# A change to a kernel

A Trainium2 kernel in Tile. Each change is traced through the code before it is run; then its result is given, and at the end why.

## The inputs

From the reference program:

~~~python
kernel_name = 'mk_flamingo_gated_d2_seqx_r8_10b4d6'
~~~

The reference program's inputs, by name, type and shape:

~~~text
x: float32 [4, 256, 256]
ctx_1024: float32 [4, 1601, 128]
mask_BxS2_bf1: bool [4, 1601]
g_xattn: float32 [2]
g_ffn: float32 [2]
L0_xattn_Wq: float32 [256, 256]
L0_xattn_bq: float32 [256]
L0_xattn_Wk: float32 [128, 256]
L0_xattn_bk: float32 [256]
L0_xattn_Wv: float32 [128, 256]
L0_xattn_bv: float32 [256]
L0_xattn_Wkv_dca: float32 [128, 512]
L0_xattn_bkv_dca: float32 [512]
L0_xattn_qn_w: float32 [16]
L0_xattn_qn_b: float32 [16]
L0_xattn_kn_w: float32 [16]
L0_xattn_kn_b: float32 [16]
L0_xattn_kn_dca_w: float32 [16]
L0_xattn_kn_dca_b: float32 [16]
L0_xattn_Wo: float32 [256, 256]
L0_xattn_bo: float32 [256]
L0_ffn_sw1: float32 [128, 256]
L0_ffn_swg: float32 [128, 256]
L0_ffn_sw2: float32 [256, 128]
L0_ffn_rw1: float32 [16, 128, 64]
L0_ffn_rwg: float32 [16, 128, 64]
L0_ffn_rw2: float32 [16, 64, 128]
L0_ffn_Wg: float32 [16, 256]
L0_ffn_Wdown: float32 [64, 256]
L0_ffn_Wup: float32 [256, 64]
L0_ffn_biases: float32 [16]
L1_xattn_Wq: float32 [256, 2048]
L1_xattn_Wk: float32 [128, 1024]
L1_xattn_Wv: float32 [128, 1024]
L1_xattn_Wo: float32 [2048, 256]
L1_ffn_W_up: float32 [1024, 256]
L1_ffn_W_gate: float32 [1024, 256]
L1_ffn_W_down: float32 [256, 1024]
~~~

## The kernel

This version passes the check below. Parts that the changes do not touch are left out, as marked.

~~~python
import math
from contextlib import ExitStack
import concourse.bass as bass
import concourse.tile as tile
from concourse import mybir
from concourse._compat import with_exitstack
from concourse.masks import make_identity
F32 = mybir.dt.float32
BF16 = mybir.dt.bfloat16
I32 = mybir.dt.int32
U8 = mybir.dt.uint8
AF = mybir.ActivationFunctionType
ALU = mybir.AluOpType
AX = mybir.AxisListType
PSUM = bass.MemoryType.PSUM
# ... lines 16 to 18 left out
P = 128
B, S, D = 4, 256, 256
NT = B * S // P
# ... lines 22 to 26 left out
NKT = (S2 + P - 1) // P
TAIL = S2 % P
TMAIN = TAIL - DCA
H = 16
# ... lines 31 to 46 left out
def tile_gated_cross_blocks(ctx: ExitStack, tc: tile.TileContext, a: dict, out: bass.AP):
    nc = tc.nc
    base = ctx.enter_context(tc.tile_pool(name="base", bufs=1))
# ... lines 50 to 52 left out
    for t in range(NT):
        xs.append(base.tile([P, D], F32, name=f"x{t}"))
    def load_x(t):
        nc.sync.dma_start(out=xs[t], in_=a["x"][t * P : (t + 1) * P, :])
    xnT = [base.tile([P, DC, S], F32, name=f"xnT{b}") for b in range(B)]
    ident = base.tile([P, P], F32, name="ident")
    make_identity(nc, ident)
    ident_bf = base.tile([P, P], BF16, name="ident_bf")
    nc.vector.tensor_copy(ident_bf, ident)
    ones = base.tile([P, P], F32, name="ones")
    nc.gpsimd.memset(ones, 1.0)
    nhalf = base.tile([P, 4 * H], F32, name="nhalf")
    nc.gpsimd.memset(nhalf, -0.5)
    gate = base.tile([P, 4], F32, name="gate")
    def load_gates():
        for i, n in enumerate(("g_xattn", "g_ffn")):
# ... lines 69 to 81 left out
    def layernorm_T(b, pst, tag="ps_t"):
        for _ in layernorm_steps(b, pst, tag):
            pass
    def layernorm_steps(b, pst, tag="ps_t"):
        mv = small.tile([P, QT, 2], F32, name="ln_mv")
        for i in range(QT):
            st = small.tile([P, 6], F32, name="ln_st")
            nc.vector.bn_stats(st, xs[b * QT + i])
            nc.vector.bn_aggr(mv[:, i, :], st)
        rstd = small.tile([P, QT], F32, name="ln_rstd")
        nc.vector.tensor_scalar_add(rstd, mv[:, :, 1], 1e-5)
        nc.gpsimd.tensor_tensor(rstd, rstd, nhalf[:, :QT], ALU.pow)
        yield
        xns = [lnp.tile([P, D], F32, name="xn") for i in range(QT)]
        for i, xn in enumerate(xns):
            nc.vector.tensor_scalar(
                xn, xs[b * QT + i], mv[:, i, 0:1], rstd[:, i : i + 1], ALU.subtract, ALU.mult
            )
        yield
        for i, xn in enumerate(xns):
            pt = pst.tile([P, 512], F32, name=tag)
            for c in range(DC):
                nc.tensor.transpose(pt[:, c * P : (c + 1) * P], xn[:, c * P : (c + 1) * P], ident)
            nc.scalar.copy(
                xnT[b][:, :, i * P : (i + 1) * P],
                pt[:, : DC * P].rearrange("p (c t) -> p c t", c=DC),
            )
            yield
# ... lines 110 to 117 left out
    def load_feed_forward(space):
        at = 0
        def carve(rows, *shape):
            nonlocal at
            n = math.prod(shape)
            t = space[:rows, at : at + n]
            at += n
            names = "xyz"[: len(shape)]
            return t if len(shape) == 1 else t.rearrange(
                f"p ({' '.join(names)}) -> p {' '.join(names)}", **dict(zip(names, shape))
# ... lines 128 to 134 left out
        for i, n in enumerate(("rw1T", "rwgT")):
# ... lines 136 to 149 left out
    def select_steps():
        nc.gpsimd.memset(fw["sel"], 0.0)
        yield
        for k in range(PARTS):
            nc.gpsimd.affine_select(
                out=fw["sel"], in_=fw["sel"], pattern=[[-1, E], [0, P]], compare_op=ALU.not_equal, fill=1.0, base=-k * E,
# ... lines 156 to 158 left out
    NS, HS, RW, W, NP = H // 4, 4, 64, 32, 3
    VW = HD0 + 1
    KPAD = NKT * P
# ... lines 162 to 164 left out
    with ExitStack() as ph:
# ... lines 166 to 168 left out
        hp = ph.enter_context(tc.tile_pool(name="l0h", bufs=2))
        qp = ph.enter_context(tc.tile_pool(name="l0q", bufs=2))
        ps_s = ph.enter_context(tc.tile_pool(name="l0ps_s", bufs=3, space=PSUM))
        ps_o = ph.enter_context(tc.tile_pool(name="l0ps_o", bufs=1, space=PSUM))
        ps_m = ph.enter_context(tc.tile_pool(name="l0ps_m", bufs=1, space=PSUM))
        groups = [[0, 1, 2], [3, 4, 5], [6, 7, 8], [9, 10, 11], [12]]
        GN = 3
        def load_group(b, gi):
            k0 = groups[gi][0] * P
            n = min(GN * P, NMAIN - k0)
            t = fix.tile([P, GN * P], F32, name="ctxg", bufs=4)
            nc.sync.dma_start(out=t[:, :n], in_=a["ctxT"][:, b, k0 : k0 + n])
            return t
        wkv = wp.tile([P, 2 * D], F32, name="wkv")
        bkv = wp.tile([P, 2 * D], F32, name="bkv")
        nc.sync.dma_start(out=wkv[:, :D], in_=a["L0_xattn_Wk"])
        nc.sync.dma_start(out=wkv[:, D:], in_=a["L0_xattn_Wv"])
        fetched = {(0, 0): load_group(0, 0)}
        for t in range(QT):
            load_x(t)
        nc.sync.dma_start(out=bkv[:, :D], in_=a["L0_xattn_bk"].partition_broadcast(P))
        nc.sync.dma_start(out=bkv[:, D:], in_=a["L0_xattn_bv"].partition_broadcast(P))
        fetched[0, 1] = load_group(0, 1)
        wq = load(wp, "wq0", [P, DC, D], a["L0_xattn_Wq"].rearrange("(c p) n -> p c n", p=P))
        bq = bcast_row(wp, "L0_xattn_bq", D)
        fetched.update({(0, gi): load_group(0, gi) for gi in range(2, 4)})
        hn = {n: bcast_row(wp, f"L0_xattn_{n}", HD0) for n in ("qn_w", "qn_b", "kn_w", "kn_b", "kn_dca_w", "kn_dca_b")}
        early = ph.enter_context(ExitStack())
        lp = early.enter_context(tc.tile_pool(name="l0last", bufs=1))
        NB = B * DCA
        cd = lp.tile([P, NB], F32, name="cd")
        nc.sync.dma_start(out=cd.rearrange("p (b k) -> p b k", b=B), in_=a["ctxT"][:, :, NMAIN:])
        wdca = load(lp, "wdca", [P, 2 * D], a["Wkv_dca"])
        bdca = bcast_row(lp, "bkv_dca", 2 * D)
        load_gates()
        wo = load(wp, "wo0", [P, DC, D], a["L0_xattn_Wo"].rearrange("(c p) n -> p c n", p=P))
        bo = bcast_row(wp, "L0_xattn_bo", D)
        for t in range(QT, NT):
            load_x(t)
        kTs = [t.bitcast(BF16).rearrange("p (c k) -> p c k", c=H // 2) for t in kTs_f]
        vps = [fix.tile([P, NKT, H * VW + W - VW], F32, name=f"vp{i}") for i in range(2)]
        kps = [fix.tile([P, GN, H, RW], BF16, name=f"kp{i}") for i in range(2)]
        kp_last = fix.tile([P, 1, H, RW], BF16, name="kp_last")
        qps = [fix.tile([P, NP, QT, HS, RW], BF16, name=f"qp{i}") for i in range(2)]
        nc.gpsimd.memset(kp_last, 0.0)
        for t, n in ((kps[0], P), (kps[1], P), (kp_last, TMAIN)):
            nc.gpsimd.memset(t[:n, :, :, NP * HD0 :], 0.0)
            nc.gpsimd.memset(t[:n, :, :, NP * HD0 : NP * HD0 + 1], 1.0)
        for t in qps:
            nc.gpsimd.memset(t[:, :, :, :, NP * HD0 :].rearrange("p n i h e -> p (n i h) e"), 0.0)
        def center(t3):
            g = t3.shape[1]
            sm = small.tile([P, 2 * H], F32, name="cen", bufs=2)
            nc.vector.reduce_sum(sm[:, :g], t3, axis=AX.X)
            nc.vector.tensor_scalar_mul(sm[:, :g], sm[:, :g], 1.0 / HD0)
            nc.vector.tensor_tensor(t3, t3, bc_last(sm[:, :g], HD0), ALU.subtract)
        for t in (wkv, bkv):
            center(t.rearrange("p (h e) -> p h e", e=2 * HD0)[:, :, :HD0])
        def zero_padding():
            for t in vps:
                nc.gpsimd.memset(t[:, : NKT - 1, H * VW :], 0.0)
                nc.gpsimd.memset(t[:, NKT - 1], 0.0)
                ones_col = t[:, :, : H * VW].rearrange("p t (h e) -> p t h e", e=VW)[:, :, :, HD0]
                nc.gpsimd.memset(ones_col[:, : NKT - 1], 1.0)
                nc.gpsimd.memset(ones_col[:TMAIN, NKT - 1], 1.0)
            nc.gpsimd.memset(kTs[0][:, :, NMAIN:], 0.0)
        def split(dsts, src, eng, first_eng=None):
            def first():
                nc.scalar.copy(dsts[0], src)
                (first_eng or eng).tensor_tensor(src, src, dsts[0], ALU.subtract)
            def second():
# ... lines 240 to 254 stand in the diff
            def square():
                nc.scalar.activation(sq[:n, :g], src, AF.Square)
# ... lines 257 to 263 stand in the diff
        bmask = wp.tile([P, HG], F32, name="bmask")
        kdb = [wp.tile([P, DC, HG, DCA], F32, name=f"kdb{b}") for b in range(B)]
        vdb = [wp.tile([P, DC, HG, HD0], F32, name=f"vdb{b}") for b in range(B)]
        def prepare_last():
            nc.gpsimd.memset(bmask, 1.0)
            nc.gpsimd.affine_select(
                out=bmask, in_=bmask, pattern=[[-HD0, HG]], compare_op=ALU.is_ge, fill=0.0, base=0, channel_multiplier=1
            )
            nc.gpsimd.affine_select(
                out=bmask, in_=bmask, pattern=[[HD0, HG]], compare_op=ALU.is_ge, fill=0.0, base=HD0 - 1, channel_multiplier=-1
            )
            rep = lp.tile([NB, B, HG, DCA], F32, name="rep", bufs=1)
            for b in range(B):
                nc.gpsimd.tensor_copy(
                    rep[:, b], ident[:NB, b * DCA : (b + 1) * DCA].unsqueeze(1).to_broadcast([NB, HG, DCA])
                )
            pm = ps_m.tile([P, 512], F32, name="ps_m")
            nc.tensor.matmul(pm[:NB], lhsT=cd, rhs=wdca, start=True, stop=True)
            kd = lp.tile([P, H, HD0], F32, name="kd", bufs=1)
            vd = lp.tile([P, H, HD0], F32, name="vd", bufs=1)
            ph3, bd3, bm3 = (x.rearrange("p (h e) -> p h e", e=2 * HD0) for x in (pm[:NB], bdca[:NB], bkv[:NB]))
            nc.vector.tensor_tensor(kd[:NB], ph3[:, :, :HD0], bd3[:, :, :HD0], ALU.add)
            nc.vector.tensor_tensor(vd[:NB], ph3[:, :, HD0:], bd3[:, :, HD0:], ALU.add)
            nc.gpsimd.tensor_tensor(vd[:NB], vd[:NB], bm3[:, :, HD0:], ALU.add)
            center_n = small.tile([P, H], F32, name="cen_d", bufs=1)
            nc.vector.reduce_sum(center_n[:NB], kd[:NB], axis=AX.X)
            nc.vector.tensor_scalar_mul(center_n[:NB], center_n[:NB], 1.0 / HD0)
            nc.vector.tensor_tensor(kd[:NB], kd[:NB], bc_last(center_n[:NB], HD0), ALU.subtract)
            sqd = lp.tile([P, H, HD0], F32, name="sqd", bufs=1)
            nc.scalar.activation(sqd[:NB], kd[:NB], AF.Square)
            nc.vector.reduce_sum(v0[:NB, (NKT + QT) * H :], sqd[:NB], axis=AX.X)
            yield
            nc.gpsimd.tensor_tensor(kd[:NB], kd[:NB], bc_last(v0[:NB, (NKT + QT) * H :], HD0), ALU.mult)
            nc.gpsimd.tensor_tensor(kd[:NB], kd[:NB], bc_mid(hn["kn_dca_w"][:NB], H), ALU.mult)
            nc.gpsimd.tensor_tensor(kd[:NB], kd[:NB], bc_mid(hn["kn_dca_b"][:NB], H), ALU.add)
            yield
            pt = ps_m.tile([P, 512], F32, name="ps_m")
            for c in range(DC):
                nc.tensor.transpose(
                    pt[:, c * NB : (c + 1) * NB],
                    kd[:NB, c * HG : (c + 1) * HG, :].rearrange("p h d -> p (h d)"),
                    ident[:NB, :NB],
                )
            kdT = lp.tile([P, DC, NB], F32, name="kdT", bufs=1)
            nc.scalar.copy(kdT.rearrange("p c t -> p (c t)"), pt[:, : DC * NB])
            for b in range(B):
                for c in range(DC):
                    nc.gpsimd.tensor_tensor(
                        kdb[b][:, c], bc_mid(kdT[:, c, b * DCA : (b + 1) * DCA], HG), bc_last(bmask, DCA), ALU.mult
                    )
            yield
            for b in range(0, B, 2):
                pv = ps_m.tile([P, 512], F32, name="ps_m")
                for k in range(2):
                    nc.tensor.matmul(
                        pv[:, k * D : (k + 1) * D],
                        lhsT=rep[:, b + k].rearrange("p h k -> p (h k)"),
                        rhs=vd[:NB].rearrange("p h d -> p (h d)"),
                        start=True,
                        stop=True,
                    )
                for k in range(2):
                    for c in range(DC):
                        nc.vector.tensor_tensor(
                            vdb[b + k][:, c],
                            pv[:, k * D + c * P : k * D + (c + 1) * P].rearrange("p (h d) -> p h d", d=HD0),
                            bc_last(bmask, HD0),
                            ALU.mult,
                        )
                yield
        def key_project(b, gi, ctxg, kns, i):
            t = groups[gi][i]
            n = P if t < NKT - 1 else TMAIN
            if i == 0:
                kns[gi] = hp.tile([P, GN * H, HD0], F32, name="kn")
            pm = ps_m.tile([P, 512], F32, name="ps_m")
            nc.tensor.matmul(pm[:n], lhsT=ctxg[:, i * P : i * P + n], rhs=wkv, start=True, stop=True)
            p3, b3 = (x.rearrange("p (h e) -> p h e", e=2 * HD0) for x in (pm[:n], bkv[:n]))
            nc.vector.tensor_tensor(kns[gi][:n, i * H : (i + 1) * H], p3[:, :, :HD0], b3[:, :, :HD0], ALU.add)
            nc.scalar.copy(
                vps[b % 2][:n, t, : H * VW].rearrange("p (h e) -> p h e", e=VW)[:, :, :HD0], p3[:, :, HD0:]
            )
        def first_pair(t0, kn):
            pm = ps_s.tile([P, 2, 512], F32, name="ps_s")
            m, n = (2, P) if t0 < NKT - 1 else (1, TMAIN)
            for k in range(m):
                gi, i = divmod(t0 + k, GN)
                nc.tensor.matmul(
                    pm[:n, k], lhsT=fetched[0, gi][:, i * P : i * P + n], rhs=wkv, start=True, stop=True
# ... lines 353 to 355 left out
            nc.vector.tensor_tensor(
# ... lines 357 to 359 left out
                ALU.add,
# ... lines 361 to 364 left out
        def parts_of(gi):
            return kp_last if gi == len(groups) - 1 else kps[gi % 2]
        def key_parts(gi, kns):
            g = groups[gi]
            n = P if g[0] < NKT - 1 else TMAIN
            src = kns[gi][:n, : len(g) * H]
            kf = parts_of(gi)[:n, : len(g)].rearrange("p i h e -> p (i h) e")
# ... lines 372 to 374 left out
        def key_turn(b, gi):
            for i, t in enumerate(groups[gi]):
                n = P if t < NKT - 1 else (TMAIN + 15) // 16 * 16
                nc.sync.dma_start_transpose(
                    out=kTs[b % 2][:, :, t * P : t * P + n],
                    in_=parts_of(gi)[:n, i].rearrange("p h e -> p (h e)"),
                )
# ... lines 382 to 385 left out
        def query_project(b, i):
            pm = ps_m.tile([P, 512], F32, name="ps_m")
            for c in range(DC):
                nc.tensor.matmul(
                    pm[:, :D], lhsT=xnT[b][:, c, i * P : (i + 1) * P], rhs=wq[:, c, :], start=c == 0, stop=c == DC - 1
                )
            nc.vector.tensor_tensor(qraw[:, i].rearrange("p h d -> p (h d)"), pm[:, :D], bq, ALU.add)
        def query_parts(b):
            q3 = qraw.rearrange("p i h d -> p (i h) d")
            kb = hp.tile([P, GN * H, HD0], F32, name="kb", bufs=1)[:, : QT * H]
            def affine():
                nc.vector.tensor_tensor(q3, q3, bc_mid(hn["qn_w"], QT * H), ALU.mult)
                nc.vector.tensor_tensor(q3, q3, bc_mid(hn["qn_b"], QT * H), ALU.add)
            def fold():
                nc.vector.tensor_tensor(kb, q3, bc_mid(hn["kn_b"], QT * H), ALU.mult)
                nc.vector.reduce_sum(qcs[b % 2].rearrange("p i h -> p (i h)"), kb, axis=AX.X)
                nc.vector.tensor_tensor(kb, q3, bc_mid(hn["kn_w"], QT * H), ALU.mult)
            return (
                scale_heads(q3, P, QT * H)
                + [affine, fold]
                + split([qns[b % 2][:, j].rearrange("p i h e -> p (i h) e") for j in range(NP)], kb, nc.vector)
            )
        def last_tokens(b):
            qn = qraw
            for i in range(QT):
                pt = ps_m.tile([P, 512], F32, name="ps_m")
# ... lines 412 to 418 left out
                pm = ps_m.tile([P, 512], F32, name="ps_m")
# ... lines 420 to 438 left out
                nc.vector.tensor_tensor(pd, pd, bc_last(sm, DCA), ALU.mult)
                yield
                pt = ps_m.tile([P, 512], F32, name="ps_m")
# ... lines 442 to 448 left out
                pm = ps_m.tile([P, 512], F32, name="ps_m")
# ... lines 450 to 459 left out
        def stage_queries(b, s):
            qt = qps[s % 2]
            nc.gpsimd.memset(qt[:, :, :, :, NP * HD0].rearrange("p n i h -> p (n i) h"), 0.0)
            for j in range(NP):
                for i in range(QT):
                    nc.gpsimd.tensor_copy(
                        qt[:, j, i, :, : NP * HD0].rearrange("p h (n d) -> p h n d", d=HD0),
                        qns[b % 2][:, j, i, s * HS : (s + 1) * HS].unsqueeze(2).to_broadcast([P, HS, NP, HD0]),
                    )
        turned = {}
        def turn_queries(key, s):
            t = turned[key] = qp.tile([P, NP, QT, 2, P], BF16, name="qTs", bufs=4)
            nc.sync.dma_start_transpose(
                out=t.rearrange("p n i r q -> p (n i r) q"), in_=qps[s % 2].rearrange("p n i h e -> p (n i h e)")
            )
        CHUNKS = [(0, GN * P), (GN * P, GN * P), (2 * GN * P, GN * P), (3 * GN * P, NMAIN - 3 * GN * P)]
        greatest_of = {}
        def greatest_tile(u, n, i, r):
# ... lines 478 to 481 left out
            c0, w = CHUNKS[n]
            ps = ps_s.tile([P, 2, 512], F32, name="ps_s")
            for j in range(NP):
                for k in range(2):
                    rows = slice(k * RW, (k + 1) * RW)
                    nc.tensor.matmul(
                        ps[:, k, :w],
                        lhsT=qT[rows, j, i, r, :],
                        rhs=kT[rows, 2 * s + r, c0 : c0 + w],
# ... lines 491 to 495 left out
        def shift(u):
# ... lines 497 to 501 left out
            nc.vector.tensor_tensor(mx, mx, qc, ALU.add)
# ... lines 503 to 507 left out
        PAIRS = [(j, min(2, NKT - j)) for j in range(0, NKT, 2)]
        TILES = [(j, nj, r) for j, nj in PAIRS for r in (0, 2)]
# ... lines 510 to 520 left out
                            ps[:, k, jj * S : (jj + 1) * S].rearrange("p (i q) -> p i q", i=QT),
                            lhsT=kT[rows, 2 * s + r // 2, (j + jj) * P : (j + jj + 1) * P],
                            rhs=qT[rows, n, :, r // 2, :],
                            start=n == 0,
                            stop=n == NP - 1,
                        )
            e = ep.tile([P, 2, 512], F32, name="e")
            nc.scalar.activation(e[:, :, : nj * S], ps[:, :, : nj * S], AF.Exp)
            made[u, j, r] = e
        summed = {}
        def weigh(u, j, nj):
            b, s = slabs[u]
            if j == 0:
                summed[u] = ps_o.tile([P, 512], F32, name="ps_o")
            for jj in range(nj):
                for r in (0, 2):
                    for k in range(2):
                        h = s * HS + r + k
                        nc.tensor.matmul(
                            summed[u][(r + k) * W : (r + k + 1) * W, :S],
                            lhsT=vps[b % 2][:, j + jj, h * VW : h * VW + W],
                            rhs=made[u, j, r][:, k, jj * S : (jj + 1) * S],
                            start=j + jj == 0,
                            stop=j + jj == NKT - 1,
                        )
            for r in (0, 2):
                del made[u, j, r]
        def finish(u):
            b, s = slabs[u]
            oT = qp.tile([P, S], F32, name="oT", bufs=1)
            def take():
                nc.scalar.copy(oT, summed.pop(u)[:, :S])
            def norm():
                pt = ps_m.tile([P, 512], F32, name="ps_m")
                for i in range(QT):
                    nc.tensor.transpose(pt[:, i * P : (i + 1) * P], oT[:, i * P : (i + 1) * P], ident)
                for i in range(QT):
                    o3 = pt[:, i * P : (i + 1) * P].rearrange("p (h e) -> p h e", e=W)
                    rs = small.tile([P, HS], F32, name="rs0")
                    nc.vector.reciprocal(rs, o3[:, :, HD0])
                    on = qp.tile([P, HS, HD0], F32, name="on")
                    nc.vector.tensor_tensor(on, o3[:, :, :HD0], bc_last(rs, HD0), ALU.mult)
                    dst = aos[b % 2][i][:, s * HS * HD0 : (s + 1) * HS * HD0].rearrange("p (h d) -> p h d", d=HD0)
                    nc.gpsimd.tensor_tensor(dst, dst, on, ALU.add)
            steps = {0: [take], 2: [norm]}
            if s == NS - 1:
                aoT = {}
                def turn(i):
                    pt = ps_m.tile([P, 512], F32, name="ps_m")
                    for c in range(DC):
                        nc.tensor.transpose(pt[:, c * P : (c + 1) * P], aos[b % 2][i][:, c * P : (c + 1) * P], ident)
                    aoT[i] = qp.tile([P, DC, P], F32, name="aoT0")
                    nc.scalar.copy(aoT[i].rearrange("p c t -> p (c t)"), pt[:, : DC * P])
                def out_project(i):
                    t = b * QT + i
                    pm = ps_m.tile([P, 512], F32, name="ps_m")
                    for c in range(DC):
                        nc.tensor.matmul(pm[:, :D], lhsT=aoT[i][:, c, :], rhs=wo[:, c, :], start=c == 0, stop=c == DC - 1)
                    y = qp.tile([P, D], F32, name="y0", bufs=1)
                    nc.vector.tensor_tensor(y, pm[:, :D], bo, ALU.add)
                    nc.vector.scalar_tensor_tensor(xs[t], y, gate[:, 0:1], xs[t], ALU.mult, ALU.add)
                for i in range(QT):
                    steps[4 + i] = [lambda i=i: turn(i)]
                    steps[6 + i] = [lambda i=i: out_project(i)]
            return steps
        slabs = [(b, s) for b in range(B) for s in range(NS)]
# ... lines 587 to 607 stand in the diff
        def iterate(plan, at, it, count, stride=1):
            place(plan, at, [lambda: next(it, None)] * count, stride)
        nk0, ns0 = NKT * H * HD0, (NKT - 2 * GN) * H * HD0
        kn0 = kTs_f[1][:, :nk0].rearrange("p (g e) -> p g e", e=HD0)
        sq0 = kTs_f[1][:, nk0 : nk0 + ns0].rearrange("p (g e) -> p g e", e=HD0)
        v0 = lp.tile([P, (NKT + QT + 1) * H], F32, name="v0")
        nc.gpsimd.memset(v0, 1.0)
# ... lines 615 to 621 stand in the diff
                nc.scalar.activation(sq0[:n, (lo - t0) * H : (hi - t0) * H], kn0[:n, lo * H : hi * H], AF.Square)
            yield
            for n, lo, hi in todo:
                nc.vector.reduce_sum(v0[:n, lo * H : hi * H], sq0[:n, (lo - t0) * H : (hi - t0) * H], axis=AX.X)
            yield
        def parts(gi, first_eng):
            g = groups[gi]
            n = P if g[0] < NKT - 1 else TMAIN
            cols = slice(g[0] * H, (g[-1] + 1) * H)
            src = kn0[:n, cols]
            nc.gpsimd.tensor_tensor(src, src, bc_last(v0[:n, cols], HD0), ALU.mult)
            kf = parts_of(gi)[:n, : len(g)].rearrange("p i h e -> p (i h) e")
            for step in split([kf[:, :, j * HD0 : (j + 1) * HD0] for j in range(NP)], src, nc.gpsimd, first_eng):
                step()
            key_turn(0, gi)
        kv3 = [x.rearrange("p (h e) -> p h e", e=2 * HD0)[:, :, :HD0] for x in (wkv, bkv)]
        q3 = qraw.rearrange("p i h d -> p (i h) d")
        qcol = NKT * H
        last = prepare_last()
        ln0 = layernorm_steps(0, ps_m, "ps_m")
        center(kv3[0])
        next(ln0)
        center(kv3[1])
        first_pair(0, kn0)
        next(ln0)
        first_pair(2, kn0)
        for _ in ln0:
            pass
        lot = squares(0, GN)
        next(lot)
        center(wq.rearrange("p c (h e) -> p (c h) e", e=HD0))
        center(bq.rearrange("p (h e) -> p h e", e=HD0))
        next(lot)
        deviations(0, GN * H)
        query_project(0, 0)
        first_pair(4, kn0)
        query_project(0, 1)
        lot = squares(GN, 2 * GN)
        next(lot)
        sqq = hp.tile([P, GN * H, HD0], F32, name="sq", bufs=1)[:, : QT * H]
        nc.scalar.activation(sqq, q3, AF.Square)
        parts(0, nc.gpsimd)
        next(lot)
        deviations(GN * H, 2 * GN * H)
        nc.vector.reduce_sum(v0[:, qcol : qcol + QT * H], sqq, axis=AX.X)
        deviations(qcol, qcol + QT * H)
        for n in ("qn_w", "qn_b"):
            nc.gpsimd.tensor_scalar(hn[n], hn[n], HD0**-0.5, None, ALU.mult)
        nc.vector.tensor_tensor(q3, q3, bc_last(v0[:, qcol : qcol + QT * H], HD0), ALU.mult)
        affine, fold, first_split, second_split = query_parts(0)[3:]
        fetched[0, 4] = load_group(0, 4)
        first_pair(6, kn0)
        affine()
        first_pair(8, kn0)
        parts(1, nc.gpsimd)
        zero_padding()
        fold()
        first_pair(10, kn0)
        first_pair(12, kn0)
        next(last)
        lot = squares(2 * GN, NKT)
        next(lot)
        first_split()
        second_split()
        stage_queries(0, 0)
        turn_queries((0, 0), 0)
        next(lot)
        deviations(2 * GN * H, NKT * H)
        deviations(qcol + QT * H, qcol + (QT + 1) * H)
        stage_queries(0, 1)
        turn_queries((1, 0), 1)
        parts(2, nc.vector)
        for g in GREATEST[:8]:
            greatest_tile(0, *g)
        parts(3, nc.gpsimd)
        for g in GREATEST[8:12]:
            greatest_tile(0, *g)
        parts(4, nc.gpsimd)
        next(last)
        for g in GREATEST[12:]:
            greatest_tile(0, *g)
        next(last)
        shift(0)
        turn_queries((0, 1), 0)
        for g in GREATEST[:8]:
            greatest_tile(1, *g)
        stage_queries(0, 2)
        turn_queries((2, 0), 2)
        nc.gpsimd.memset(kTs[1][:, :, NMAIN:], 0.0)
        next(last)
        for _ in last:
            pass
        nc.scalar.activation(gate, gate, AF.Tanh)
        early.close()
        ep = ph.enter_context(tc.tile_pool(name="l0e", bufs=4))
        SLOTS = len(TILES)
        COUNT = [1, 1, 1, 1, 1, 1, 2] * 2
        todo = [(u, g) for u in range(1, len(slabs)) for g in GREATEST][8:]
# ... lines 720 to 757 stand in the diff
                    for slot, steps in finish(u - 1).items():
                        for step in steps:
                            place(plan, base_slot + slot, [step])
                for _ in range(COUNT[k]):
                    if todo:
                        v, g = todo.pop(0)
                        greatest_tile(v, *g)
                        if g == GREATEST[-1]:
                            shift(v)
                            turn_queries((v, 1), slabs[v][1])
                attend_tile(u, k)
                if k % 2 == 1 and k > 1:
                    weigh(u, *PAIRS[k // 2 - 1])
                run(plan, base_slot + k)
            turned.pop((u, 1))
            turned.pop((u, 0), None)
        end = len(slabs) * SLOTS
        weigh(len(slabs) - 1, *PAIRS[-1])
        for steps in finish(len(slabs) - 1).values():
            for step in steps:
                step()
        for _ in layernorm_steps(B - 1, ps_m, "ps_m"):
            pass
        keep_order(began)
    TQ, SETS = 32, 4
    KS = (S2 + SETS - 1) // SETS
    NB1 = (KS + TQ - 1) // TQ
    KP = NB1 * TQ
    CW = (SETS - 1) * KS + KP
    l1_stack = ExitStack()
    l1w = l1_stack.enter_context(tc.tile_pool(name="l1w", bufs=1, side="right"))
    ctxT = [l1w.tile([P, CW], F32, name=f"ctxT{b}") for b in range(B)]
    aq = l1w.tile([P, DC, H, P], F32, name="aq")
    vo = l1w.tile([P, H, D], F32, name="vo")
    masks, gates = {}, {}
    def prepare_mask(b):
        m8 = l1w.tile([P, S2], U8, name="m8")
        nc.sync.dma_start(out=m8, in_=a["mask"][b].partition_broadcast(P))
        ms = l1w.tile([P, KS], U8, name="ms")
        nc.gpsimd.memset(ms, 0.0)
        for i in range(SETS):
            n = min(KS, S2 - i * KS)
            nc.sync.dma_start(
                out=ms[i * TQ : (i + 1) * TQ, :n], in_=a["mask"][b, i * KS : i * KS + n].partition_broadcast(TQ)
            )
        yield
        masks[b] = l1w.tile([P, KS], F32, name="mk", bufs=2)
        nc.gpsimd.tensor_scalar(masks[b], ms, 1.0, -MASKED, ALU.subtract, ALU.mult)
        some = small.tile([P, 1], F32, name="some", bufs=2)
        nc.vector.tensor_reduce(some, m8, AX.X, ALU.max)
        gates[b] = small.tile([P, 1], F32, name="gate_b", bufs=2)
        nc.vector.tensor_tensor(gates[b], some, gate[:, 1:2], ALU.mult)
        yield
    with ExitStack() as ph:
        space = kTs_f[(B - 1) % 2]
        wk1 = fw["wk1"]
        wv1 = space[:, : NKV * HD1]
        wq1 = space[:, NKV * HD1 : NKV * HD1 + DC * H * HD1].rearrange("p (c n) -> p c n", c=DC)
        fp = ph.enter_context(tc.tile_pool(name="l1f", bufs=1))
        ft = ph.enter_context(tc.tile_pool(name="l1ft", bufs=2))
        wo1 = fp.tile([P, H, D], F32, name="wo1")
        nc.sync.dma_start(out=wv1, in_=a["L1_xattn_Wv"])
        for h in range(0, H, 4):
            cols = slice(h * HD1, (h + 4) * HD1)
            nc.sync.dma_start(out=wq1[:, :, cols], in_=a["L1_xattn_Wq"].rearrange("(c p) n -> p c n", p=P)[:, :, cols])
            nc.sync.dma_start(out=wo1[:, h : h + 4], in_=a["L1_xattn_Wo"].rearrange("(h p) n -> p h n", p=P)[:, h : h + 4])
        for b in range(B):
            nc.sync.dma_start(out=ctxT[b][:, :S2], in_=a["ctxT"][:, b, :])
            nc.gpsimd.memset(ctxT[b][:, S2:], 0.0)
        def fold_steps():
            for kv in range(NKV):
                cols = slice(kv * HD1, (kv + 1) * HD1)
                for r in range(GRP):
# ... lines 831 to 834 left out
                    if r == 0:
                        for i, w in enumerate((wk1, wv1)):
# ... lines 837 to 861 left out
        ps_h = ph.enter_context(tc.tile_pool(name="f0ps_h", bufs=2, space=PSUM))
        ps_acc = ph.enter_context(tc.tile_pool(name="f0ps_acc", bufs=2, space=PSUM))
        def squared_relu_times(dst, pg, pv, pw=None):
# ... lines 865 to 867 left out
            nc.vector.tensor_tensor(t1, pv, g, ALU.mult)
            if pw is not None:
                g2 = ep.tile([P, 512], F32, name="wgt_g")
                nc.vector.tensor_tensor(g2, pw, g, ALU.mult)
                g = g2
            nc.gpsimd.tensor_tensor(dst, t1, g, ALU.mult)
        HALF = 512
        for half in range(B * S // HALF):
            bs = range(half * HALF // S, (half + 1) * HALF // S)
            def from_x(ps, w, m):
                for k, b in enumerate(bs):
# ... lines 879 to 884 left out
            for i in range(HALF // P):
# ... lines 886 to 894 left out
                nc.vector.tensor_tensor(rank, prob, rbias, ALU.add)
# ... lines 896 to 900 left out
                nc.vector.scalar_tensor_tensor(wsel, rank, TAKEN, prob, ALU.is_equal, ALU.mult)
                nc.vector.reduce_sum(wsum, wsel, axis=AX.X)
                nc.vector.reciprocal(wsum, wsum)
                nc.vector.tensor_scalar(wsel, wsel, wsum, 2.5, ALU.mult, ALU.mult)
# ... lines 905 to 928 left out
            def add_pair(e, hTs):
                for i, hT in enumerate(hTs):
# ... lines 931 to 955 left out
            for i in range(HALF // P):
# ... lines 957 to 960 left out
                nc.vector.scalar_tensor_tensor(xs[t], py[:, :D], gate[:, 2:3], xs[t], ALU.mult, ALU.add)
# ... lines 962 to 968 left out
    with ExitStack() as ph:
        TT = S // TQ
        ps_sc = ph.enter_context(tc.tile_pool(name="l1ps_sc", bufs=4, space=PSUM))
        ps_m = ph.enter_context(tc.tile_pool(name="l1ps_m", bufs=1, space=PSUM))
        ps_o = ph.enter_context(tc.tile_pool(name="l1ps_o", bufs=1, space=PSUM))
        ps_y = ph.enter_context(tc.tile_pool(name="l1ps_y", bufs=1, space=PSUM))
        ps_n = ph.enter_context(tc.tile_pool(name="l1ps_n", bufs=1, space=PSUM))
# ... lines 976 to 985 left out
        def quantise():
            flat = [w.rearrange("p c n -> p (c n)") for w in fws]
            asum = small.tile([P, 3], F32, name="asum")
            for i, w in enumerate(flat):
                nc.vector.tensor_reduce(asum[:, i : i + 1], w, AX.X, ALU.add, apply_absolute_value=True)
                yield
            pm = ps_m.tile([P, 512], F32, name="ps_m")
            nc.tensor.matmul(pm[:, :3], lhsT=ones, rhs=asum, start=True, stop=True)
            scale = small.tile([P, 3], F32, name="qscale")
            nc.vector.tensor_scalar(scale, pm[:, :3], 1.0 / (D * FF), 1e-8, ALU.mult, ALU.add)
# ... lines 996 to 1000 left out
            for i, w in enumerate(flat):
                for c0, n in chunks(DC * FF, 256):
                    s = slice(c0, c0 + n)
                    up = ap.tile([P, 256], F32, name="q_up")
                    dn = ap.tile([P, 256], F32, name="q_dn")
                    nc.vector.tensor_scalar(up, w[:, s], hi[:, i : i + 1], scale[:, i : i + 1], ALU.is_gt, ALU.mult)
                    nc.vector.tensor_scalar(dn, w[:, s], lo[:, i : i + 1], scale[:, i : i + 1], ALU.is_lt, ALU.mult)
                    nc.gpsimd.tensor_tensor(up, up, dn, ALU.subtract)
                    nc.gpsimd.tensor_tensor(up, up, w[:, s], ALU.subtract)
                    nc.gpsimd.tensor_tensor(w[:, s], w[:, s], up, ALU.add)
# ... lines 1011 to 1017 left out
        def prepare_ctx(b):
            cx = contexts[b] = kvp.tile([P, NB1, P], F32, name="cx1")
            for g0 in range(0, NB1, 4):
# ... lines 1021 to 1028 left out
                pt = ps_m.tile([P, 512], F32, name="ps_m")
# ... lines 1030 to 1035 left out
        def project(u):
            b, h = units[u]
            queries[u] = sp.tile([P, S], F32, name="qT1")
            pm = ps_m.tile([P, 512], F32, name="ps_m")
# ... lines 1040 to 1042 left out
        def scores(u, t):
# ... lines 1044 to 1055 left out
            nc.vector.tensor_tensor_reduce(
                out=prs[u % 3][:, t, :KS], in0=ps[:, :KS], in1=masks[b], scale=-1.0, scalar=3.0e38,
                op0=ALU.add, op1=ALU.min, accum_out=least[u][:, t : t + 1],
# ... lines 1059 to 1066 left out
        def weigh_sets(u):
# ... lines 1068 to 1079 left out
            nc.vector.tensor_tensor(part, w, pn[:TT, P : 2 * P].rearrange(by_set, q=TQ), ALU.mult)
            nc.vector.reduce_sum(low, part.rearrange("p a q -> p q a"), axis=AX.X)
            nc.vector.reciprocal(low, low)
            nc.vector.tensor_tensor(w, w, bc_mid(low, SETS), ALU.mult)
# ... lines 1084 to 1088 left out
            for half in range(2):
                ts = slice(half * HALF, (half + 1) * HALF)
                p = prs[u % 3][:, ts, :KS]
                nc.gpsimd.tensor_tensor(p, p, bc_last(factors[:, ts], KS), ALU.mult)
# ... lines 1093 to 1123 left out
        def add_out(b):
            for i in range(QT):
                t = b * QT + i
                nc.vector.scalar_tensor_tensor(xs[t], ys[b][:, i], gates[b], xs[t], ALU.mult, ALU.add)
        units = [(b, h) for b in range(B) for h in range(H)]
        plan = {}
        def place(beat, *steps):
            plan.setdefault(beat, []).extend(steps)
# ... lines 1132 to 1136 left out
        for u, (b, h) in enumerate(units):
            k = 2 * u
            sets = weigh_sets(u)
            place((k + 2, MADE), once(sets), once(sets))
            place((k + 2, AFTER), once(sets))
            place((k + 3, MADE), once(sets), once(sets))
            for half in range(2):
                place((k + 4 + half, TURNED), lambda u=u, half=half: turn(u, half))
            cut = (NB1 + 1) // 2
            for half, blocks in enumerate((range(cut), range(cut, NB1))):
                place((k + 6 + half, THEN), *(lambda u=u, n=n: attend(u, n) for n in blocks))
            place((k + 7, AFTER), lambda u=u: take(u))
            place((k + 8, AFTER), lambda u=u: project_out(u))
            if u + 2 < len(units):
                place((k + 1, AFTER), lambda u=u: project(u + 2))
            if h == H - 1:
                place((k + 9, THEN), lambda b=b: add_out(b))
                norm = layernorm_steps(b, ps_m, "ps_m")
                for i in (0, 1, 2, 3):
                    place((k + 10 + i, AFTER), once(norm))
            if h == H - 3 and b + 1 < B:
                ready = prepare_mask(b + 1)
                place((k, AFTER), once(ready))
                place((k + 2, AFTER), once(ready))
        for b in range(B):
            cx = prepare_ctx(b)
            first = max(0, 2 * H * b - 4)
            for i in range(8):
                place((first + i // 2 if b == 0 else first + i, AFTER), once(cx))
        background = quantise()
        for i in range(3 + 1 + 24):
            place((6 + 3 * i, AFTER), once(background))
        beat = 0
        while plan or beat < 2 * len(units):
# ... lines 1171 to 1175 left out
            for where in range(4):
                for step in plan.pop((beat, where), []):
                    step()
# ... lines 1179 to 1181 left out
    with ExitStack() as ph:
        hp = ph.enter_context(tc.tile_pool(name="f1h", bufs=2))
        op = ph.enter_context(tc.tile_pool(name="f1o", bufs=2))
        ps_u = ph.enter_context(tc.tile_pool(name="f1ps_u", bufs=2, space=PSUM))
        ps_g = ph.enter_context(tc.tile_pool(name="f1ps_g", bufs=2, space=PSUM))
        ps_y = ph.enter_context(tc.tile_pool(name="f1ps_y", bufs=2, space=PSUM))
        wu, wgt, wd = fws
        for half in range(2):
            bs = range(half * 2, half * 2 + 2)
            hT = hp.tile([P, NFC, 512], F32, name="hT1")
            for f in range(NFC):
                pu = ps_u.tile([P, 512], F32, name="ps_u")
                pg = ps_g.tile([P, 512], F32, name="ps_g")
                for ps, w in ((pu, wu), (pg, wgt)):
                    for k, b in enumerate(bs):
# ... lines 1197 to 1206 left out
                nc.vector.tensor_tensor(hT[:, f, :], pg, act, ALU.mult)
            for i in range(4):
# ... lines 1209 to 1213 left out
                nc.vector.scalar_tensor_tensor(yo, py, gate[:, 3:4], xs[t], ALU.mult, ALU.add)
# ... lines 1215 to 1222 left out
def kernel(**inputs):
# ... lines 1224 to 1230 left out
    laid["x"] = given["x"].reshape(B * S, D)
# ... lines 1232 to 1247 left out
    out = nc.dram_tensor("out_0_dram", (B * S, D), _mybir.dt.float32, kind="ExternalOutput").ap()
# ... lines 1249 to 1251 left out
    return r.results[0]["out_0_dram"].reshape(B, S, D)
~~~

## The check

Each version is built for the chip and then run in the instruction-level simulator with its race detector on. The run must end, and the outputs must be finite and agree with the reference within bounds. A version can fail by a data race, a semaphore race, a deadlock, NaN or inf, wrong values, a read of memory that it has not written, or a refusal by the build. The simulator fills memory that was never written with NaN and refuses most reads of bytes that still belong to an earlier tile. Tile gives a tile its slot at its first write; tiles of one tag take their slots in the order in which the code first writes them, while other ready work may be reordered; a deadlock over slots is found when the kernel is built.

## Change 1, to the kernel above

~~~diff
--- before.py
+++ after.py
@@ -240,15 +240,21 @@
                 nc.scalar.copy(dsts[1], src)
                 eng.tensor_tensor(dsts[2], src, dsts[1], ALU.subtract)
             return [first, second]
-        def newton_rsqrt(v, n, g):
-            y = lp.tile([P, NKT * H], F32, name="nr_y")[:n, :g]
-            t = lp.tile([P, NKT * H], F32, name="nr_t")[:n, :g]
+        def newton_rsqrt(v, y, t):
             nc.vector.tensor_scalar(y.bitcast(I32), v.bitcast(I32), 1, None, ALU.arith_shift_right)
             nc.vector.tensor_scalar(y.bitcast(I32), y.bitcast(I32), -1.0, 1597463007.0, ALU.mult, ALU.add)
             for k in range(3):
                 nc.vector.tensor_tensor(t, y, y, ALU.mult)
                 nc.vector.scalar_tensor_tensor(t, t, -0.5, v, ALU.mult, ALU.mult)
                 nc.vector.scalar_tensor_tensor(v if k == 2 else y, t, 1.5, y, ALU.add, ALU.mult)
+        def pool_rsqrt(v, y, t):
+            nc.vector.tensor_scalar(y.bitcast(I32), v.bitcast(I32), 1, None, ALU.arith_shift_right)
+            nc.vector.tensor_scalar(y.bitcast(I32), y.bitcast(I32), -1.0, 1597463007.0, ALU.mult, ALU.add)
+            for k in range(3):
+                nc.gpsimd.tensor_tensor(t, y, y, ALU.mult)
+                nc.gpsimd.tensor_tensor(t, t, v, ALU.mult)
+                nc.gpsimd.tensor_scalar(t, t, -0.5, 1.5, ALU.mult, ALU.add)
+                nc.gpsimd.tensor_tensor(v if k == 2 else y, t, y, ALU.mult)
         def scale_heads(src, n, g):
             sq = hp.tile([P, GN * H, HD0], F32, name="sq", bufs=1)
             v = small.tile([P, GN * H], F32, name="hn_var", bufs=2)[:n, :g]
@@ -257,7 +263,8 @@
             def rsqrt():
                 nc.vector.reduce_sum(v, sq[:n, :g], axis=AX.X)
                 nc.vector.tensor_scalar(v, v, 1.0 / HD0, 1e-6, ALU.mult, ALU.add)
-                nc.gpsimd.tensor_tensor(v, v, nhalf[:n, :g], ALU.pow)
+                space = sq.rearrange("p g e -> p (g e)")[:n]
+                pool_rsqrt(v, space[:, :g], space[:, g : 2 * g])
             def scale():
                 nc.gpsimd.tensor_tensor(src, src, bc_last(v, HD0), ALU.mult)
             return [square, rsqrt, scale]
@@ -587,21 +594,33 @@
         def place(plan, at, steps, stride=1):
             for k, step in enumerate(steps):
                 plan.setdefault(at + k * stride, []).append(step)
-        def plan_keys(plan, b, p, l, offsets):
+        def plan_keys(plan, b, base, at, l):
             ctxg, kns = {}, {}
             for gi, g in enumerate(groups):
                 def fetch(gi=gi):
                     ctxg[gi] = fetched.pop((b, gi), None) or load_group(b, gi)
-                place(plan, max(p[0], p[gi] - 8), [fetch])
-                for i in range(len(g)):
-                    place(plan, p[gi] + i, [lambda gi=gi, i=i: key_project(b, gi, ctxg[gi], kns, i)])
-                def begin(gi=gi, at=l[gi]):
+                place(plan, base + max(at[0][0], at[gi][0] - 8), [fetch])
+                for i, slot in enumerate(at[gi]):
+                    place(plan, base + slot, [lambda gi=gi, i=i: key_project(b, gi, ctxg[gi], kns, i)])
+                def begin(gi=gi, slot=base + l[gi]):
                     steps = key_parts(gi, kns)
                     steps[0]()
-                    for o, step in zip(offsets[1:], steps[1:]):
-                        place(plan, at + o, [step])
-                    place(plan, at + offsets[-1] + 1, [lambda: key_turn(b, gi)])
-                place(plan, l[gi], [begin])
+                    for o, step in zip((1, 3, 4, 6), steps[1:]):
+                        place(plan, slot + o, [step])
+                    place(plan, slot + 7, [lambda: key_turn(b, gi)])
+                place(plan, base + l[gi], [begin])
+        def plan_queries(plan, b, base, ln_at, project_at, at):
+            ln = layernorm_steps(b, ps_m, "ps_m")
+            for slot in ln_at:
+                iterate(plan, base + slot, ln, 1)
+            for i, slot in enumerate(project_at):
+                place(plan, base + slot, [lambda i=i: query_project(b, i)])
+            def begin():
+                steps = query_parts(b)
+                steps[0]()
+                for slot, step in zip(at[1:], steps[1:]):
+                    place(plan, base + slot, [step])
+            place(plan, base + at[0], [begin])
         def run(plan, slot):
             for step in plan.pop(slot, []):
                 step()
@@ -615,7 +634,8 @@
         def deviations(c0, c1):
             v = v0[:, c0:c1]
             nc.vector.tensor_scalar(v, v, 1.0 / HD0, 1e-6, ALU.mult, ALU.add)
-            newton_rsqrt(v, P, c1 - c0)
+            y, t = (lp.tile([P, NKT * H], F32, name=f"nr_{k}")[:, : c1 - c0] for k in "yt")
+            newton_rsqrt(v, y, t)
         def squares(t0, t1):
             todo = [(n, lo, hi) for n, lo, hi in ((P, t0, min(t1, NKT - 1)), (TMAIN, NKT - 1, t1)) if lo < hi]
             for n, lo, hi in todo:
@@ -720,38 +740,35 @@
         plan = {}
         iterate(plan, 1, last_tokens(0), 12)
         fetched.update({(1, gi): load_group(1, gi) for gi in range(2)})
+        KEYS = (
+            [[0, 3, 4], [15, 17, 18], [20, 21, 22], [24, 25, 26], [28]],
+            [[0, 1, 3], [8, 9, 10], [13, 14, 15], [19, 20, 21], [26]],
+        )
+        PARTS_AT = ([6, 19, 23, 27, 30], [4, 11, 17, 23, 28])
         for u, (b, s) in enumerate(slabs):
             base_slot = u * SLOTS
             if s == NS - 1 and b + 2 < B:
                 fetched.update({(b + 2, gi): load_group(b + 2, gi) for gi in range(2)})
             if s == 0 and b + 1 < B:
-                n = b + 1
-                plan_keys(
-                    plan, n, *([x + base_slot for x in v] for v in ([0, 7, 14, 21, 28], [3, 10, 17, 24, 31])), [0, 1, 5, 6, 8]
-                )
-                ln = layernorm_steps(n, ps_m, "ps_m")
-                for slot in (0, 2, 4, 5):
-                    iterate(plan, base_slot + slot, ln, 1)
-                place(plan, base_slot + 6, [lambda n=n: query_project(n, 0)])
-                place(plan, base_slot + 8, [lambda n=n: query_project(n, 1)])
-                def begin_queries(n=n, at=base_slot + 10):
-                    steps = query_parts(n)
-                    steps[0]()
-                    for o, step in zip((1, 4, 5, 7, 9, 11), steps[1:]):
-                        place(plan, at + o, [step])
-                place(plan, base_slot + 10, [begin_queries])
-                iterate(plan, base_slot + 44, last_tokens(n), 12)
+                plan_keys(plan, b + 1, base_slot, KEYS[b > 0], PARTS_AT[b > 0])
+                iterate(plan, base_slot + 32, last_tokens(b + 1), 12)
+                if b == 0:
+                    plan_queries(plan, 1, base_slot, [0, 3, 9, 10], [13, 14], [15, 16, 18, 19, 20, 21, 23])
+                if b + 2 < B:
+                    plan_queries(
+                        plan, b + 2, base_slot + NS * SLOTS, [-8, -6, -4, -3], [-2, -1], [0, 1, 3, 4, 6, 8, 10]
+                    )
             if s == 0 and b > 0:
                 ln = layernorm_steps(b - 1, ps_m, "ps_m")
-                for slot in (27, 29, 31, 33):
+                for slot in (25, 27, 29, 31):
                     iterate(plan, base_slot + slot, ln, 1)
             if (b, s) == (B - 1, 0):
                 load_feed_forward(kTs_f[b % 2 - 1])
                 iterate(plan, base_slot + 20, select_steps(), 4, 8)
             if u + 3 < len(slabs):
                 b2, s2 = slabs[u + 3]
-                place(plan, base_slot + 10, [lambda b2=b2, s2=s2: stage_queries(b2, s2)])
-                place(plan, base_slot + 13, [lambda u=u, s2=s2: turn_queries((u + 3, 0), s2)])
+                place(plan, base_slot + 11, [lambda b2=b2, s2=s2: stage_queries(b2, s2)])
+                place(plan, base_slot + 14, [lambda u=u, s2=s2: turn_queries((u + 3, 0), s2)])
             for k in range(SLOTS):
                 if k == 0 and u > 0:
                     weigh(u - 1, *PAIRS[-1])
~~~

### Trace

1. Hunks in order.
 - `newton_rsqrt(v, y, t)` takes its scratch from the caller. `pool_rsqrt` is new: seed on DVE, three iterations on Pool.
 - `scale_heads.rsqrt` uses the tile `sq` (tag `sq`, hp, bufs=1) as scratch instead of Pool `pow`.
 - `plan_keys` takes explicit slot lists, with offsets 1, 3, 4, 6 and a turn at +7. `plan_queries` is new.
 - `deviations` allocates `nr_y` and `nr_t` in lp.
 - The main plan gets `KEYS` and `PARTS_AT`. `last_tokens` moves to +32, queries for b+2 are planned a batch ahead, layernorms move to 25..31, staging to +11 and the query turn to +14.

2. Scratch in `sq`. HD0 = 256/16 = 16, so `sq` holds 48·16 = 768 floats per partition. With g = 48, `space[:, :g]` is columns 0..47 and `space[:, g : 2 * g]` is 48..95; with g = 32 (queries) they are 0..31 and 32..63. Both lie inside the tile and are disjoint. Is the square destroyed before it is reduced? `nc.vector.reduce_sum(v, sq[:n, :g], axis=AX.X)` comes first, and the seed writes `y` after it. The seed overwrites columns of `sq` that the reduce reads, so Tile orders them. `t` is written by `nc.gpsimd.tensor_tensor(t, y, y, ALU.mult)` before it is read.

3. Arithmetic and legality. t = y², t = t·v, t = −0.5t + 1.5, y = t·y is Newton for 1/sqrt, the same as the DVE form. On k == 2 the product goes into `v`, whose last read is earlier in that iteration. All operands are SBUF fp32, so Pool's lack of PSUM access does not matter. The Pool/DVE hand-offs cross engines, and Tile places those waits. `nc.gpsimd.tensor_scalar` with two immediates also occurs in `prepare_mask`. Integer shift and multiply stay on DVE.

4. `deviations`: `(lp.tile(...)[:, : c1 - c0] for k in "yt")` yields two tiles named `nr_y` and `nr_t`, at the old size. All calls precede `early.close()`. `newton_rsqrt` has no other printed caller, since `scale_heads` uses `pool_rsqrt`.

5. Step counts. Keys: square, rsqrt, scale, first, second. `steps[0]()` plus four offsets covers five. Queries: 3 + affine, fold + 2 = 7, and each `at` list has 7 entries. Layernorm has four yields and four slots. SLOTS = 14 (7 pairs × 2) and NS = 4, so a batch is 56 slots.

6. Do parts begin after their projections? First list: 6 after 4, 19 after 18, 23 after 22, 27 after 26, 30 after 28. Second: 4 after 3, 11 after 10, 17 after 15, 23 after 21, 28 after 26. Fetches sit at or before the first projection: 0, 7, 12, 16, 20, or 0, 0, 5, 11, 18. A fetch sharing a slot with its projection is placed first. `ctxg` bufs=4: the fifth load of a batch (slot 20 or 18) reuses group 0's slot, last read at 4 or 3.

7. Tag `kn`, bufs=2, first list. First writes are at 0, 15, 20, 24, 28; last reads, in `second` at l+6, are at 12, 25, 29, 33, 36. Group 3's first write at slot 24 needs group 1's slot, which `second` reads at 25. Group 4 at 28 needs group 2's, read at 29. So the code writes a tile before the code that frees its slot. Is there a cycle? The blocked instruction is `nc.vector.tensor_tensor(kns[gi][:n, ...` of group 3. Group 1's `second` needs group 1's `first` (slot 23) and writes `kps[1]`, whose earlier reader is an old turn. It uses neither `ps_m`, a later `kn` tile nor group 3's data.

8. Can engine order close that cycle? In strict trace order, yes: group 2's seed at slot 24 stands behind the blocked DVE write, Pool's iterations for group 2 wait on the seed, and Pool's group 1 subtract at 25 follows them. But the blocked write has no slot, and other ready work may be reordered, so the seed can be issued past it. The remaining dependence graph has no cycle. `ps_m` (bufs=1) stays held meanwhile, yet group 1's `second` needs no PSUM. `keep_order(began)` is left out in its definition; what it chains is not printed. The second list has no overlap: last reads 10, 17, 23 precede first writes 13, 19, 26.

9. Other single-slot tags. `sq`: square/rsqrt pairs in batch 0 are 6/7, 15/16 (query), 19/20, 23/24, 27/28, 30/31. In later batches the query's 0/1 precedes 4/5. No pair is interleaved. `hn_var` lives from +1 to +3, with two buffers. `kb` belongs to one query at a time.

10. `qraw`. `last_tokens(0)` runs slots 1..12, and `query_project(1, 0)` overwrites at 13. Query 1's affine is at 19; `last_tokens(1)` runs 32..43; query 2 projects at 54 and 55, with parts from 56 and affine at 60; `last_tokens(2)` is at 88..99, before query 3 at 110. Every read finds its own batch. The last case is `last_tokens(3)` at 144, after affine at 116.

11. Double-buffered query state. Query b+2 writes `qcs[b % 2]` and `qns[b % 2]` from slot 62 on, relative to batch b. The last staging of batch b is at its slot 11, and its last `shift` comes at slot 34, before its last slab at 42. New `qns` is complete at slot 23 (batch 0) or 10, and is first staged at 14 + 11 = 25. This closes.

12. `qps` staging. The eighth greatest tile of a slab falls at k = 6, so `shift(u + 1)` and its turn come at slot 6, before staging at 11 overwrites `qps[(u + 1) % 2]`. The turn at 14 runs in the next slab's slot 0; greatest tiles for u+3 start at its k = 7.

13. Keys. Turns land at 13, 26, 30, 34, 37, or 11, 18, 24, 30, 35. Greatest tiles for the next batch begin at 28 + 7 = 35, eight of them by 41. The prologue runs `GREATEST[:8]` before `parts(3)` and `[12:]` after `parts(4)`, so those eight need only early groups, while the tail chunk comes from slot 46 on. `vps` is overwritten in slot 0 by `run`, after `weigh(u - 1, *PAIRS[-1])` in that slot. `kps` reuse: group 1's turn at 26 precedes group 3's first split at 31.

14. `aos` and layernorm. `last_tokens(b+1)` writes the other parity at 32, after the final projection of b−1 at slot 7, and finishes at 43, before the first `norm`. Layernorm of b−1 at 25 follows that projection. Layernorm of b+2 reads untouched `xs` and fills `xnT[b+2]` by slot 53, before the projection at 54.

15. Weighing. No stale read or misplaced step appears. The riskiest new access is group 3's `kn` write at slot 24 ahead of its slot's release; it is closed by `second` depending on nothing that write produces, given that ready work may pass it. A slot deadlock at build remains the main alternative. The forecast is a pass.

Verdict before the run: it passes the check (chance of passing: 75 in 100).

### Result

The version deadlocked.

~~~text
DeadlockException: Deadlock detected!
Tile kn_1657 (needed by I-1660, InstTensorTensor from kernel.py::349) is waiting for a slot of tag 'kn' (without tag= or offset=, a tile's tag is its name) of pool 'l0h' (bufs=2); all of that tag's slots are held by kn_1300, kn_1504.
Tile ps_m_1709 (needed by I-1710, InstMatmult from kernel.py::347) is waiting for a slot of tag 'ps_m' (without tag= or offset=, a tile's tag is its name) of pool 'l0ps_m' (bufs=1); all of that tag's slots are held by ps_m_1658.
If the tiles on a line above must be live at the same time, raise bufs= for their tag or give some of them another tag.
  line 1266, in kernel: with _tile.TileContext(nc) as tc:
~~~

## Trying a fix

Step 7 found it: kn_1657 is group 3's tile, written by I-1660 at slot 24, while kn_1300 (group 1, read until 25) and kn_1504 hold both buffers. Step 8 wrongly excused it. ps_m_1658 stays held, blocking ps_m_1709. Groups 3 and 4 must begin after slots 25 and 29.

~~~diff
--- before.py
+++ after.py
@@ -742,8 +742,8 @@
         fetched.update({(1, gi): load_group(1, gi) for gi in range(2)})
         KEYS = (
-            [[0, 3, 4], [15, 17, 18], [20, 21, 22], [24, 25, 26], [28]],
+            [[0, 3, 4], [15, 17, 18], [20, 21, 22], [26, 27, 28], [30]],
             [[0, 1, 3], [8, 9, 10], [13, 14, 15], [19, 20, 21], [26]],
         )
-        PARTS_AT = ([6, 19, 23, 27, 30], [4, 11, 17, 23, 28])
+        PARTS_AT = ([6, 19, 23, 29, 31], [4, 11, 17, 23, 28])
         for u, (b, s) in enumerate(slabs):
             base_slot = u * SLOTS
~~~

Group 3 first writes kn at 26, after group 1's last read at 25; group 4 at 30, after group 2's at 29. The sq pairs become 29/30 and 31/32, still separate, and at most two hn_var tiles live. Turns fall at 36 and 38, before the tail chunk's greatest tiles from 46 on. No space is added. The risk is a second slot deadlock in left-out steps, such as last_tokens from 32, or one in a later batch. Chance of passing: 82 in 100.

The patched version passed the check.

The run confirms that the two retimed lists pass the check; the patched version was not run on a chip. The patch cures the fault: group 3 projects two slots later, group 4 likewise, and their parts follow at 29 and 31. No run tested either move alone. "Groups 3 and 4 must begin after slots 25 and 29" holds only where the tag keeps two buffers and the readers in groups 1 and 2 stay at those slots; moving those readers earlier would be another retiming. The start of the tail chunk at 46 rests on left-out lines.

## Why change 1 failed

The deciding rule, from the code and the message: with two slots in a tag, both held, a third tile's first write must not come, in the code's order, before the last reader of the first, unless the work that leads to that reader is known to be free to pass the blocked write.

The message does not name what stops `second` from passing. Likely, it is engine order: group 2's `rsqrt` runs in slot 24 after group 3's projection, so its DVE seed stands behind the blocked add, Pool's iterations wait for the seed, and group 1's later work waits behind them.

Before the change the lists kept this order. Parts began at 10 and 17 for groups 1 and 2, and the last offset was 8, so their last readers came at 18 and 25, before the first writes of groups 3 and 4 at 21 and 28.

On a chip. The build stops while the instructions are being ordered, so no program exists and nothing reaches a chip.

The trace in hindsight. Step 7 recounted the slots correctly for both overlaps. Step 8 even wrote out the cycle, then dismissed it: "the seed can be issued past it. The remaining dependence graph has no cycle." That assumed that the builder would move work past a blocked write because other ready work may be reordered. The held `ps_m` was mentioned but not followed to the next projection's matmul, the second wait in the message. The engine of group 1's subtract also stands in lines left out, so that link was asserted without a printed line.

Against this, the second list, which step 8 found free of overlap, shows the order that avoids the question: each first write after the freeing read. The patched version gives the first list the same order. Step 15 named the right risk and closed it with the same assumption.

To carry over. When a change retimes steps that share a tag with few buffers, list each tile's first write and last reader in code order. Where engine order may be fixed, as by `keep_order(began)`, and a write comes before the reader that frees its slot, forecast a deadlock unless a printed line makes the reader independent of everything queued behind that write; do not rely on reordering there.
